# A change to a kernel

A Trainium2 kernel in raw Bass. Each change is traced through the code before it is run; then its result is given, and at the end why.

## The inputs

From the reference program:

~~~python
kernel_name = 'mk_conv_seq_d2_conv_nhwc128_r4_410a8e'
~~~

The reference program's inputs, by name, type and shape:

~~~text
x: float32 [1, 128, 128, 32]
L0_conv_ln1_w: float32 [32]
L0_conv_ln1_b: float32 [32]
L0_conv_left1: float32 [32, 32]
L0_conv_left2: float32 [32, 32]
L0_conv_right1: float32 [32, 32]
L0_conv_right2: float32 [32, 32]
L0_conv_ln2_w: float32 [32]
L0_conv_ln2_b: float32 [32]
L0_conv_out_w: float32 [32, 32]
L0_conv_gate: float32 [32, 32]
L1_conv_W_left: float32 [32, 32]
L1_conv_b_left: float32 [32]
L1_conv_W_right: float32 [32, 32]
L1_conv_b_right: float32 [32]
L1_conv_W_gate: float32 [32, 32]
L1_conv_b_gate: float32 [32]
L1_conv_W_eq: float32 [32, 32]
L1_conv_b_eq: float32 [32]
L1_conv_W_out: float32 [32, 32]
L1_conv_b_out: float32 [32]
L1_conv_ln_scale: float32 [32]
L1_conv_ln_bias: float32 [32]
~~~

## The kernel

This version passes the check below.

~~~python
import concourse.bass as bass
from concourse import mybir
from contextlib import ExitStack
P = 128
CH = 32
GRP = P // CH
CHUNKS = 8
SPC = P // CHUNKS
COLS = SPC * CH
BLK = COLS // P
EPS = 1e-5
MATS = ["left1", "right1", "left2", "right2", "gate0", "out0", "wleft", "weq", "wgate", "wright", "wout"]
VECS = ["ln1_w", "ln1_b", "ln2_w", "ln2_b", "b_left", "b_eq", "b_right", "b_gate", "b_out"]
ROWS = ["ln_scale", "ln_bias"]
SUMS1 = [(0, 8), (8, 16), (16, 32), (32, 48), (48, 64), (64, 96), (96, 112), (112, 128)]
ROOTS1 = [(0, 8), (8, 16), (16, 32), (32, 48), (48, 64), (64, 96), (96, 128)]
TURNS = [(0, 8), (8, 16)] + [(16 * n, 16 * n + 16) for n in range(1, 8)]
OWN_CENTRE = 1
WARM_UP = 10
SPLIT_FROM = 2
LOW_POOL = [2, 3]
LOW_DVE = [c for c in range(SPLIT_FROM, CHUNKS) if c not in LOW_POOL]
POOL_SQ = 5
FIRST2 = 3 * SPC
GATE0_BANK = [0, 1, 3, 4, 5, 6, 7, 3]
GATES_FIRST = 2
ROOTS3 = [(0, 2), (2, 4), (4, 6), (6, 7), (7, 8)]
ROOT3_AT = {5: 0, 7: 1, 9: 2}
SCALE_AT = {6: [0], 7: [1], 8: [2], 9: [3]}
BIAS_AT = {7: [0], 8: [1], 9: [2, 3]}
def holding(ranges, s):
    return next(n for n, (lo, hi) in enumerate(ranges) if lo <= s < hi)
def pair_layers(nc, x, weights, rows, out):
    fp32, fp32r = mybir.dt.float32, mybir.dt.float32r
    ALU, ACT, AX = mybir.AluOpType, mybir.ActivationFunctionType, mybir.AxisListType
    x_tok_dram = x[0].rearrange("s r c -> r s c")
    out_tok_dram = out[0].rearrange("s r c -> r s c")
    n_w = weights.shape[1]
    with ExitStack() as ctx:
        def sb(name, shape, dt=fp32):
            return ctx.enter_context(nc.sbuf_tensor(name, shape, dt))
        def sem(name):
            return ctx.enter_context(nc.semaphore(name))
        w_rep = sb("w_rep", [P, n_w])
        row_rep = sb("row_rep", [P, len(ROWS), CH])
        mask = sb("mask", [P, GRP, CH])
        ident = sb("ident", [P, P])
        centre_blk = sb("centre_blk", [P, P])
        lr_blk = sb("lr_blk", [P, GRP, 4, CH])
        lr_high = sb("lr_high", [P, GRP, 4, CH], fp32r)
        lr_low = sb("lr_low", [P, GRP, 4, CH], fp32r)
        gate0_blk = sb("gate0_blk", [P, P])
        out0_raw_blk = sb("out0_raw_blk", [P, P])
        out0_scaled = sb("out0_scaled", [P, CH])
        out0_blk = sb("out0_blk", [P, P])
        q_bias = sb("q_bias", [P, 1])
        leq = sb("leq", [P, CH])
        leq_blk = sb("leq_blk", [P, P])
        centre_scaled = sb("centre_scaled", [P, P])
        wout_scaled = sb("wout_scaled", [P, P])
        leq_bias = sb("leq_bias", [P, 1])
        gate1_bias = sb("gate1_bias", [P, 1])
        gate1_blk = sb("gate1_blk", [P, P])
        proj_high = sb("proj_high", [P, 2, P], fp32r)
        proj_low = sb("proj_low", [P, 2, P], fp32r)
        right_blk = sb("right_blk", [P, P])
        right_bias = sb("right_bias", [P, 1])
        wout_mean = sb("wout_mean", [P, 1])
        wout_c = sb("wout_c", [P, CH])
        wout_blk = sb("wout_blk", [P, P])
        x_tok = sb("x_tok", [P, P, CH])
        xc = sb("xc", [P, P, CH])
        sq = sb("sq", [P, P, CH])
        xnT = sb("xnT", [P, CHUNKS, COLS])
        xn_high = sb("xn_high", [P, 3, COLS], fp32r)
        xn_low = sb("xn_low", [P, 3, COLS], fp32r)
        sig_lr = sb("sig_lr", [P, 3, COLS])
        lr = sb("lr", [P, 2 * CH, P])
        p_sb = sb("p_sb", [P, CH, P])
        acc_p = sb("acc_p", [P, 4, P])
        acc_q = sb("acc_q", [P, 2, 4, P])
        gT = sb("gT", [P, CHUNKS, COLS])
        st = sb("st", [P, 3, P])
        sums1 = sb("sums1", [P, 4, P])
        std = sb("std", [P, 3, P])
        rstd = sb("rstd", [P, 3, P])
        eps = sb("eps", [P, 1])
        scratch = sb("scratch", [P, 1])
        t_tok = sb("t_tok", [P, 2, SPC, CH])
        tT = sb("tT", [P, 2, COLS])
        u = sb("u", [P, 2, COLS])
        x1T = sb("x1T", [P, 3, COLS])
        x1_high, x1_low = xn_high, xn_low
        x1_sum = sb("x1_sum", [P, CHUNKS, BLK])
        rsum = sb("rsum", [P, CHUNKS, BLK])
        sig1 = sb("sig1", [P, 2, COLS])
        o_a = sb("o_a", [P, 2, COLS])
        oT = sb("oT", [P, 2, COLS])
        p_sq = sq[:].rearrange("p s c -> p (s c)").rearrange("p (e s) -> p e s", s=P)
        y = lr[:, 0:CH, :].rearrange("p f s -> p (f s)").rearrange("p (s c) -> p s c", c=CH)
        yn = lr[:, CH:2 * CH, :].rearrange("p f s -> p (f s)").rearrange("p (s c) -> p s c", c=CH)
        bank = ctx.enter_context(nc.psum_tensor("bank", [P, 8, COLS], fp32))
        def vec(name):
            i = len(MATS) * CH + VECS.index(name)
            return w_rep[:, i:i + 1]
        def mat(name):
            i = MATS.index(name) * CH
            return w_rep[:, i:i + CH]
        x_in = [sem(f"x_in{b}") for b in range(len(SUMS1))]
        w_in, r_in, x_out = sem("w_in"), sem("r_in"), sem("x_out")
        zeroed, consts, blocks, centre_ready = sem("zeroed"), sem("consts"), sem("blocks"), sem("centre_ready")
        out0_scaled_ready, wprod, out0_ready = sem("out0_scaled_ready"), sem("wprod"), sem("out0_ready")
        wout_centred = sem("wout_centred")
        sum1, minus1, sumsq1, diff1 = sem("sum1"), sem("minus1"), sem("sumsq1"), sem("diff1")
        mean1, centred1_pool, squared1 = sem("mean1"), sem("centred1_pool"), sem("squared1")
        var1, root1, rstd1 = sem("var1"), sem("root1"), sem("rstd1")
        xn_ready, xn_pool = sem("xn_ready"), sem("xn_pool")
        lr_blk_ready, centre0 = sem("lr_blk_ready"), sem("centre0")
        step, eps_set, warm = sem("step"), sem("eps_set"), sem("warm")
        proj_split, x1_high_ready, x1_low_ready = sem("proj_split"), sem("x1_high_ready"), sem("x1_low_ready")
        lr_high_ready = sem("lr_high_ready")
        lr_split, xn_high_ready = sem("lr_split"), sem("xn_high_ready")
        xn_low_pool, xn_low_dve = sem("xn_low_pool"), sem("xn_low_dve")
        bo_ps, biases = sem("bo_ps"), sem("biases")
        xnT_ps, xnT_ready = sem("xnT_ps"), sem("xnT_ready")
        lr_ps, lr_sig, lr_ready = sem("lr_ps"), sem("lr_sig"), sem("lr_ready")
        tri_ps, p_ready, psq_ready = sem("tri_ps"), sem("p_ready"), sem("psq_ready")
        squares_pool, var2, root2, rstd2 = sem("squares_pool"), sem("var2"), sem("root2"), sem("rstd2")
        pool_step = sem("pool_step")
        g_ps, g_ready = sem("g_ps"), sem("g_ready")
        t0_ready, t_ready, tT_ps, tT_ready = sem("t0_ready"), sem("t_ready"), sem("tT_ps"), sem("tT_ready")
        q_ps, xT_ps, x1_ready = sem("q_ps"), sem("xT_ps"), sem("x1_ready")
        rs_ps, rs_ready, l_ps, g1_ps, sig1_ready = (
            sem("rs_ps"), sem("rs_ready"), sem("l_ps"), sem("g1_ps"), sem("sig1_ready"))
        oa_ready, oT_ready = sem("oa_ready"), sem("oT_ready")
        y_ps, y_ready, ysq_ready = sem("y_ps"), sem("y_ready"), sem("ysq_ready")
        var3, root3, rstd3 = sem("var3"), sem("root3"), sem("rstd3")
        out_scaled, ys_ps = sem("out_scaled"), sem("ys_ps")
        last_half, half_out = sem("last_half"), sem("half_out")
        scaled, final = sem("scaled"), sem("final")
        TT, Q, XT, L, G, RS, Y = 0, 1, 2, 3, 4, 5, 6
        SCALED = Q
        def low_bits(engine, c, done):
            return engine.tensor_tensor(xn_low[:, c % 3], xnT[:, c], xn_high[:, c % 3],
                                        ALU.subtract).then_inc(done, 1)
        block = ctx.enter_context(nc.Block())
        @block.sync
        def _(sp):
            for b, (lo, hi) in enumerate(SUMS1):
                sp.dma_start(x_tok[:, lo:hi, :], x_tok_dram[:, lo:hi, :]).then_inc(x_in[b], 16)
            for c in range(CHUNKS - 1):
                s = slice(c * SPC, (c + 1) * SPC)
                sp.wait_ge(final, c + 1)
                sp.dma_start(out_tok_dram[:, s, :], sq[:, s, :]).then_inc(x_out, 16)
            s = slice(P - SPC // 2, P)
            sp.wait_ge(last_half, 2)
            sp.dma_start(out_tok_dram[:, s, :], sq[:, s, :]).then_inc(x_out, 16)
            sp.wait_ge(x_out, 16 * CHUNKS)
        @block.gpsimd
        def _(pool):
            nc.gpsimd.memset(mask[:], 0.0).then_inc(zeroed, 1)
            nc.gpsimd.memset(ident[:], 0.0).then_inc(zeroed, 1)
            pool.wait_ge(zeroed, 2)
            nc.gpsimd.affine_select(out=ident[:], in_=ident[:], compare_op=ALU.not_equal, fill=1.0,
                                    base=0, pattern=[[-1, P]], channel_multiplier=1).then_inc(consts, 1)
            for g in range(GRP):
                pool.wait_ge(consts, 1 + g)
                nc.gpsimd.memset(mask[g * CH:(g + 1) * CH, g, :], 1.0).then_inc(consts, 1)
            def centre(b):
                lo, hi = SUMS1[b]
                pool.wait_ge(mean1, b + 1)
                nc.gpsimd.tensor_tensor(xc[:, lo:hi, :], x_tok[:, lo:hi, :],
                                        sums1[:, 0:1, lo:hi].rearrange("p a s -> p s a")
                                        .to_broadcast([P, hi - lo, CH]),
                                        ALU.subtract).then_inc(centred1_pool, 1)
            def normalise1(n):
                lo, hi = TURNS[n]
                pool.wait_ge(rstd1, holding(ROOTS1, lo) + 1)
                pool.wait_ge(centred1_pool, holding(SUMS1, lo) + 1 - OWN_CENTRE)
                nc.gpsimd.tensor_tensor(xc[:, lo:hi, :], xc[:, lo:hi, :],
                                        rstd[:, 0:1, lo:hi].rearrange("p a s -> p s a").to_broadcast([P, hi - lo, CH]),
                                        ALU.mult).then_inc(xn_pool, 1)
            def block_diagonal(dst, src):
                nc.gpsimd.tensor_tensor(dst.rearrange("p (g c) -> p g c", g=GRP),
                                        src.rearrange("p (a c) -> p a c", a=1).to_broadcast([P, GRP, CH]),
                                        mask[:], ALU.mult).then_inc(blocks, 1)
            def low(c):
                pool.wait_ge(xn_high_ready, c - SPLIT_FROM + 1)
                low_bits(nc.gpsimd, c, xn_low_pool)
            pool.wait_ge(consts, 5)
            pool.wait_ge(w_in, 16)
            nc.gpsimd.tensor_scalar(out0_scaled[:], mat("out0"), vec("ln2_w"), None, ALU.mult
                                    ).then_inc(out0_scaled_ready, 1)
            block_diagonal(out0_raw_blk[:], mat("out0"))
            nc.gpsimd.tensor_tensor(lr_blk[:],
                                    w_rep[:, 0:4 * CH].rearrange("p (a m c) -> p a m c", a=1, m=4)
                                    .to_broadcast([P, GRP, 4, CH]),
                                    mask[:].rearrange("p g (a c) -> p g a c", a=1).to_broadcast([P, GRP, 4, CH]),
                                    ALU.mult).then_inc(lr_blk_ready, 1)
            centre(1)
            for b in range(2, 6):
                centre(b)
                normalise1(b - 1)
            normalise1(5)
            normalise1(6)
            low(2)
            low(3)
            for b in (6, 7):
                centre(b)
            for n in (7, 8):
                normalise1(n)
            block_diagonal(gate0_blk[:], mat("gate0"))
            nc.gpsimd.tensor_tensor(leq[:], mat("wleft"), mat("weq"), ALU.add).then_inc(pool_step, 1)
            nc.gpsimd.tensor_tensor(leq_bias[:], vec("b_left"), vec("b_eq"), ALU.add).then_inc(pool_step, 1)
            pool.wait_ge(pool_step, 2)
            block_diagonal(leq_blk[:], leq[:])
            block_diagonal(gate1_blk[:], mat("wgate"))
            block_diagonal(right_blk[:], mat("wright"))
            pool.wait_ge(wout_centred, 1)
            block_diagonal(wout_blk[:], wout_c[:])
            pool.wait_ge(r_in, 16)
            pool.wait_ge(blocks, 6)
            for dst, blk in ((centre_scaled, centre_blk), (wout_scaled, wout_blk)):
                nc.gpsimd.tensor_tensor(dst[:].rearrange("p (g c) -> p g c", g=GRP),
                                        blk[:].rearrange("p (g c) -> p g c", g=GRP),
                                        row_rep[:, 0:1, :].to_broadcast([P, GRP, CH]), ALU.mult).then_inc(out_scaled, 1)
            for n, blk in enumerate((leq_blk, gate1_blk)):
                nc.gpsimd.tensor_copy(proj_high[:, n], blk[:]).then_inc(proj_split, 1)
            pool.wait_ge(proj_split, 2)
            for n, blk in enumerate((leq_blk, gate1_blk)):
                nc.gpsimd.tensor_tensor(proj_low[:, n], blk[:], proj_high[:, n],
                                        ALU.subtract).then_inc(proj_split, 1)
            for b in range(1, POOL_SQ):
                pool.wait_ge(psq_ready, b + 1)
                if b > 1:
                    pool.wait_ge(pool_step, 2 + b - 1)
                prev = p_sq[:, 0:4, :] if b == 1 else acc_q[:, 0]
                nc.gpsimd.tensor_tensor(acc_q[:, 0], prev, p_sq[:, 4 * b:4 * b + 4, :],
                                        ALU.add).then_inc(pool_step if b < POOL_SQ - 1 else squares_pool, 1)
            def normalise2(c):
                s = slice(c * SPC, (c + 1) * SPC)
                pool.wait_ge(rstd2, 1 if c * SPC < FIRST2 else 2)
                if c >= 2:
                    pool.wait_ge(tT_ps, c - 1)
                nc.gpsimd.tensor_tensor(t_tok[:, c % 2], p_sb[:, :, s].rearrange("p e s -> p s e"),
                                        rstd[:, 1:2, s].rearrange("p a s -> p s a").to_broadcast([P, SPC, CH]),
                                        ALU.mult).then_inc(t_ready, 1)
            def low1(c):
                pool.wait_ge(x1_high_ready, c + 1)
                if c >= 2:
                    pool.wait_ge(l_ps, c - 1)
                nc.gpsimd.tensor_tensor(x1_low[:, c % 2], x1T[:, c % 3], x1_high[:, c % 2],
                                        ALU.subtract).then_inc(x1_low_ready, 1)
            def times_right(c):
                pool.wait_ge(oa_ready, c + 1)
                pool.wait_ge(rs_ready, c // 2 + 1)
                if c >= 2:
                    pool.wait_ge(y_ps, c - 1)
                nc.gpsimd.tensor_tensor(oT[:, c % 2].rearrange("p (b k) -> p b k", b=BLK),
                                        o_a[:, c % 2].rearrange("p (b k) -> p b k", b=BLK),
                                        rsum[:, c:c + 1, :].rearrange("p a b -> p b a").to_broadcast([P, BLK, P]),
                                        ALU.mult).then_inc(oT_ready, 1)
            def bias3(c):
                s = slice(c * SPC, (c + 1) * SPC)
                pool.wait_ge(scaled, c + 1)
                nc.gpsimd.tensor_tensor(sq[:, s, :], yn[:, s, :], row_rep[:, 1:2, :].to_broadcast([P, SPC, CH]),
                                        ALU.add).then_inc(final, 1)
            normalise2(1)
            for i in range(CHUNKS + 2):
                if i >= 3 and i % 2:
                    times_right(i - 3)
                if 1 <= i - 1 < CHUNKS:
                    low1(i - 1)
                if i >= 3 and i % 2:
                    times_right(i - 2)
                if i + 2 < CHUNKS:
                    normalise2(i + 2)
                for c in BIAS_AT.get(i, []):
                    bias3(c)
            for c in range(4, CHUNKS - 1):
                bias3(c)
        @block.scalar
        def _(act):
            act.dma_start(w_rep[:], weights.rearrange("(a p) n -> a p n", a=1).to_broadcast([GRP, CH, n_w])
                          ).then_inc(w_in, 16)
            act.dma_start(row_rep[:], rows.rearrange("(a v) c -> a v c", a=1).to_broadcast([P, len(ROWS), CH])
                          ).then_inc(r_in, 16)
            def square1(b):
                lo, hi = SUMS1[b]
                act.wait_ge(x_in[b], 16)
                nc.scalar.activation(sq[:, lo:hi, :], x_tok[:, lo:hi, :], ACT.Square).then_inc(squared1, 1)
            def root(layer, lo, hi, done):
                nc.scalar.activation(std[:, layer, lo:hi], st[:, layer, lo:hi], ACT.Sqrt, scale=1.0 / CH,
                                     bias=eps[:]).then_inc(done, 1)
            def root1_of(b):
                lo, hi = ROOTS1[b]
                act.wait_ge(var1, holding(SUMS1, hi - 1) + 1)
                root(0, lo, hi, root1)
            def affine1(n):
                lo, hi = TURNS[n]
                c, cols = lo // SPC, slice(lo % SPC * CH, ((hi - 1) % SPC + 1) * CH)
                act.wait_ge(xnT_ps, n + 1)
                nc.scalar.activation(xnT[:, c, cols], bank[:, n % 2, cols], ACT.Identity, bias=vec("ln1_b"),
                                     scale=vec("ln1_w")).then_inc(xnT_ready, 1)
                if c >= SPLIT_FROM:
                    act.wait_ge(xnT_ready, n + 1)
                    nc.scalar.activation(xn_high[:, c % 3], xnT[:, c], ACT.Copy).then_inc(xn_high_ready, 1)
            def sigmoid_lr(c, h):
                j = 2 * c + h
                act.wait_ge(lr_ps, j + 1)
                if j >= 3:
                    act.wait_ge(lr_ready, j - 2)
                lo = 2 + 2 * (j % 3)
                src = bank[:, lo:lo + 2].rearrange("p b (s f) -> p (b s) f", f=4 * CH)
                nc.scalar.activation(sig_lr[:, j % 3].rearrange("p (s f) -> p s f", f=2 * CH),
                                     src[:, :, 0:2 * CH], ACT.Sigmoid).then_inc(lr_sig, 1)
            act.wait_ge(eps_set, 1)
            nc.scalar.activation(std[:, 0, 0:1], eps[:], ACT.Sqrt).then_inc(warm, 1)
            act.wait_ge(warm, 1)
            square1(0)
            square1(1)
            root1_of(0)
            square1(2)
            act.wait_ge(w_in, 16)
            affine1(0)
            root1_of(1)
            square1(3)
            root1_of(2)
            square1(4)
            affine1(1)
            root1_of(3)
            square1(5)
            act.wait_ge(lr_blk_ready, 1)
            nc.scalar.activation(lr_high[:], lr_blk[:], ACT.Copy).then_inc(lr_high_ready, 1)
            affine1(2)
            root1_of(4)
            square1(6)
            root1_of(5)
            for c in range(CHUNKS):
                sigmoid_lr(c, 0)
                if c == 0:
                    affine1(3)
                elif c < CHUNKS - 2:
                    affine1(c + 3)
                sigmoid_lr(c, 1)
                if c == 0:
                    square1(7)
                if c == 2:
                    root1_of(6)
            for b in range(8):
                act.wait_ge(tri_ps, b + 1)
                src = bank[:, b].rearrange("p (e s) -> p e s", e=4)
                nc.scalar.activation(p_sb[:, 4 * b:4 * b + 4, :], src, ACT.Copy).then_inc(p_ready, 1)
                nc.scalar.activation(p_sq[:, 4 * b:4 * b + 4, :], src, ACT.Square).then_inc(psq_ready, 1)
            def gate0(c):
                act.wait_ge(g_ps, c + 1)
                nc.scalar.activation(gT[:, c], bank[:, GATE0_BANK[c]], ACT.Sigmoid).then_inc(g_ready, 1)
            for c in range(GATES_FIRST):
                gate0(c)
            act.wait_ge(var2, 1)
            root(1, 0, FIRST2, root2)
            def evacuate_tT(c):
                act.wait_ge(tT_ps, c + 1)
                if c >= 2:
                    act.wait_ge(q_ps, c - 1)
                nc.scalar.activation(tT[:, c % 2], bank[:, TT], ACT.Copy).then_inc(tT_ready, 1)
            def high1(c):
                act.wait_ge(x1_ready, BLK * (c + 1))
                if c >= 2:
                    act.wait_ge(l_ps, c - 1)
                nc.scalar.activation(x1_high[:, c % 2], x1T[:, c % 3], ACT.Copy).then_inc(x1_high_ready, 1)
            def sums_of_right(m):
                act.wait_ge(rs_ps, m + 1)
                nc.scalar.activation(rsum[:, 2 * m:2 * m + 2].rearrange("p c b -> p (c b)"),
                                     bank[:, RS, 0:2 * BLK], ACT.Identity,
                                     bias=right_bias[:]).then_inc(rs_ready, 1)
            def gate1(c):
                act.wait_ge(g1_ps, c + 1)
                if c >= 2:
                    act.wait_ge(oa_ready, c - 1)
                nc.scalar.activation(sig1[:, c % 2], bank[:, G], ACT.Sigmoid, bias=gate1_bias[:]
                                     ).then_inc(sig1_ready, 1)
            def evacuate_y(c):
                s = slice(c * SPC, (c + 1) * SPC)
                src = bank[:, Y + c % 2].rearrange("p (s c) -> p s c", c=CH)
                act.wait_ge(y_ps, c + 1)
                nc.scalar.activation(sq[:, s, :], src, ACT.Square).then_inc(ysq_ready, 1)
                nc.scalar.activation(y[:, s, :], src, ACT.Copy).then_inc(y_ready, 1)
            def root3_of(b):
                act.wait_ge(var3, ROOTS3[b][1])
                root(2, ROOTS3[b][0] * SPC, ROOTS3[b][1] * SPC, root3)
            for i in range(CHUNKS + 3):
                if i < CHUNKS:
                    evacuate_tT(i)
                if i == 1:
                    act.wait_ge(var2, 2)
                    root(1, FIRST2, P, root2)
                    for c in range(GATES_FIRST, 4):
                        gate0(c)
                if i == 2:
                    for c in range(4, CHUNKS):
                        gate0(c)
                    act.wait_ge(biases, 3)
                if i >= 3 and i % 2 and i - 2 < CHUNKS:
                    sums_of_right((i - 3) // 2)
                if 0 <= i - 1 < CHUNKS:
                    high1(i - 1)
                if 0 <= i - 2 < CHUNKS:
                    gate1(i - 2)
                if i in ROOT3_AT:
                    root3_of(ROOT3_AT[i])
                if 0 <= i - 3 < CHUNKS:
                    evacuate_y(i - 3)
                if i in ROOT3_AT and i <= CHUNKS:
                    nc.scalar.activation(scratch[:], eps[:], ACT.Sigmoid)
            for b in range(len(ROOT3_AT), len(ROOTS3)):
                root3_of(b)
            s = slice(P - SPC, P - SPC // 2)
            act.wait_ge(last_half, 1)
            act.dma_start(out_tok_dram[:, s, :], sq[:, s, :]).then_inc(half_out, 16)
            act.wait_ge(half_out, 16)
        @block.vector
        def _(dve):
            steps = [0]
            def link(instruction):
                steps[0] += 1
                instruction.then_inc(step, 1)
                dve.wait_ge(step, steps[0])
            def add_x(b):
                lo, hi = SUMS1[b]
                dve.wait_ge(x_in[b], 16)
                nc.vector.tensor_reduce(sums1[:, 1, lo:hi], x_tok[:, lo:hi, :], AX.X, ALU.add).then_inc(sum1, 1)
            def mean(b):
                lo, hi = SUMS1[b]
                sums = sums1[:, 1, lo:hi]
                dve.wait_ge(sum1, b + 1)
                nc.vector.tensor_scalar(sums1[:, 0, lo:hi], sums, 1.0 / CH, None, ALU.mult).then_inc(mean1, 1)
                nc.vector.scalar_tensor_tensor(out=sums1[:, 2, lo:hi], in0=sums, scalar=-1.0 / CH, in1=sums,
                                               op0=ALU.mult, op1=ALU.mult).then_inc(minus1, 1)
            def add_squares(b):
                lo, hi = SUMS1[b]
                dve.wait_ge(squared1, b + 1)
                nc.vector.tensor_reduce(sums1[:, 3, lo:hi], sq[:, lo:hi, :], AX.X, ALU.add).then_inc(sumsq1, 1)
            def difference(first, last):
                lo, hi = SUMS1[first][0], SUMS1[last][1]
                dve.wait_ge(minus1, last + 1)
                dve.wait_ge(sumsq1, last + 1)
                nc.vector.tensor_tensor(st[:, 0, lo:hi], sums1[:, 3, lo:hi], sums1[:, 2, lo:hi],
                                        ALU.add).then_inc(diff1, last + 1 - first)
            def variance1(first, last):
                lo, hi = SUMS1[first][0], SUMS1[last][1]
                dve.wait_ge(diff1, last + 1)
                nc.vector.tensor_scalar(st[:, 0, lo:hi], st[:, 0, lo:hi], 0.0, None,
                                        ALU.max).then_inc(var1, last + 1 - first)
            def inverse1(b):
                lo, hi = ROOTS1[b]
                dve.wait_ge(root1, b + 1)
                nc.vector.reciprocal(rstd[:, 0, lo:hi], std[:, 0, lo:hi]).then_inc(rstd1, 1)
            def multiply_lr(c, h):
                j = 2 * c + h
                s = slice(c * SPC + h * SPC // 2, c * SPC + (h + 1) * SPC // 2)
                lo = 2 + 2 * (j % 3)
                src = bank[:, lo:lo + 2].rearrange("p b (s f) -> p (b s) f", f=4 * CH)
                dve.wait_ge(lr_sig, j + 1)
                nc.vector.tensor_tensor(lr[:, :, s].rearrange("p f s -> p s f"), src[:, :, 2 * CH:4 * CH],
                                        sig_lr[:, j % 3].rearrange("p (s f) -> p s f", f=2 * CH),
                                        ALU.mult).then_inc(lr_ready, 1)
            nc.vector.memset(eps[:], EPS).then_inc(eps_set, 1)
            dve.wait_ge(consts, 5)
            nc.vector.scalar_tensor_tensor(out=centre_blk[:], in0=mask[:].rearrange("p g c -> p (g c)"),
                                           scalar=-1.0 / CH, in1=ident[:], op0=ALU.mult,
                                           op1=ALU.add).then_inc(centre_ready, 1)
            add_x(0)
            mean(0)
            add_squares(0)
            difference(0, 0)
            variance1(0, 0)
            lo, hi = SUMS1[0]
            dve.wait_ge(mean1, 1)
            nc.vector.tensor_tensor(xc[:, lo:hi, :], x_tok[:, lo:hi, :],
                                    sums1[:, 0:1, lo:hi].rearrange("p a s -> p s a").to_broadcast([P, hi - lo, CH]),
                                    ALU.subtract).then_inc(centre0, 1)
            add_x(1)
            inverse1(0)
            mean(1)
            dve.wait_ge(centre0, 1)
            dve.wait_ge(rstd1, 1)
            nc.vector.tensor_tensor(xc[:, lo:hi, :], xc[:, lo:hi, :],
                                    rstd[:, 0:1, lo:hi].rearrange("p a s -> p s a").to_broadcast([P, hi - lo, CH]),
                                    ALU.mult).then_inc(xn_ready, 1)
            add_squares(1)
            add_x(2)
            difference(1, 1)
            mean(2)
            variance1(1, 1)
            add_squares(2)
            inverse1(1)
            difference(2, 2)
            dve.wait_ge(wprod, 1)
            nc.vector.tensor_tensor(out0_blk[:].rearrange("p (g c) -> p g c", g=GRP),
                                    bank[:, 7, 0:CH].rearrange("p (a c) -> p a c", a=1).to_broadcast([P, GRP, CH]),
                                    mask[:], ALU.mult).then_inc(out0_ready, 1)
            variance1(2, 2)
            nc.vector.tensor_copy(q_bias[:], bank[:, 7, CH:CH + 1]).then_inc(out0_ready, 1)
            add_x(3)
            inverse1(2)
            mean(3)
            add_squares(3)
            add_x(4)
            difference(3, 3)
            mean(4)
            variance1(3, 3)
            add_squares(4)
            inverse1(3)
            difference(4, 4)
            add_x(5)
            variance1(4, 4)
            mean(5)
            add_squares(5)
            inverse1(4)
            difference(5, 5)
            dve.wait_ge(lr_high_ready, 1)
            variance1(5, 5)
            nc.vector.tensor_tensor(lr_low[:], lr_blk[:], lr_high[:], ALU.subtract).then_inc(lr_split, 1)
            inverse1(5)
            for c in range(CHUNKS):
                multiply_lr(c, 0)
                if c + 2 in LOW_DVE:
                    dve.wait_ge(xn_high_ready, c + 2 - SPLIT_FROM + 1)
                    low_bits(nc.vector, c + 2, xn_low_dve)
                if c == 1:
                    add_x(6)
                    add_x(7)
                    mean(6)
                    mean(7)
                multiply_lr(c, 1)
                if c == 1:
                    add_squares(6)
                    add_squares(7)
                    difference(6, 7)
                    variance1(6, 7)
                if c == 2:
                    inverse1(6)
                    dve.wait_ge(w_in, 16)
                    link(nc.vector.tensor_reduce(wout_mean[:], mat("wout"), AX.X, ALU.add))
                    link(nc.vector.tensor_scalar(wout_mean[:], wout_mean[:], 1.0 / CH, None, ALU.mult))
                    nc.vector.tensor_scalar(wout_c[:], mat("wout"), wout_mean[:], None, ALU.subtract
                                            ).then_inc(wout_centred, 1)
            dve.wait_ge(bo_ps, 1)
            dve.wait_ge(blocks, 5)
            nc.vector.tensor_tensor(leq_bias[:], leq_bias[:], bank[:, 1, 0:1], ALU.subtract).then_inc(biases, 1)
            nc.vector.tensor_tensor(gate1_bias[:], vec("b_gate"), bank[:, 1, 1:2], ALU.subtract).then_inc(biases, 1)
            link(nc.vector.tensor_tensor(right_bias[:], vec("b_right"), bank[:, 1, 2:3], ALU.subtract))
            nc.vector.tensor_scalar(right_bias[:], right_bias[:], float(P), None, ALU.mult).then_inc(biases, 1)
            def tick(instruction):
                steps[0] += 1
                instruction.then_inc(step, 1)
                return steps[0]
            for b in range(1, 7):
                dve.wait_ge(p_ready, b + 1)
                prev = p_sb[:, 0:4, :] if b == 1 else acc_p[:]
                link(nc.vector.tensor_tensor(acc_p[:], prev, p_sb[:, 4 * b:4 * b + 4, :], ALU.add))
                if b > POOL_SQ:
                    dve.wait_ge(psq_ready, b + 1)
                    prev = p_sq[:, 4 * POOL_SQ:4 * POOL_SQ + 4, :] if b == POOL_SQ + 1 else acc_q[:, 1]
                    link(nc.vector.tensor_tensor(acc_q[:, 1], prev, p_sq[:, 4 * b:4 * b + 4, :], ALU.add))
            def add_last_p(s):
                return tick(nc.vector.tensor_tensor(acc_p[:, :, s], acc_p[:, :, s], p_sb[:, 28:32, s], ALU.add))
            def variance2(s, p):
                q = tick(nc.vector.tensor_tensor(acc_q[:, 1, :, s], acc_q[:, 1, :, s], p_sq[:, 28:32, s], ALU.add))
                dve.wait_ge(step, p)
                p = tick(nc.vector.tensor_tensor(acc_p[:, 0:2, s], acc_p[:, 0:2, s], acc_p[:, 2:4, s], ALU.add))
                dve.wait_ge(step, q)
                q = tick(nc.vector.tensor_tensor(acc_q[:, 0, :, s], acc_q[:, 0, :, s], acc_q[:, 1, :, s], ALU.add))
                dve.wait_ge(step, p)
                p = tick(nc.vector.tensor_tensor(acc_p[:, 0, s], acc_p[:, 0, s], acc_p[:, 1, s], ALU.add))
                dve.wait_ge(step, q)
                q = tick(nc.vector.tensor_tensor(acc_q[:, 0, 0:2, s], acc_q[:, 0, 0:2, s], acc_q[:, 0, 2:4, s],
                                                 ALU.add))
                dve.wait_ge(step, p)
                p = tick(nc.vector.tensor_tensor(acc_p[:, 1, s], acc_p[:, 0, s], acc_p[:, 0, s], ALU.mult))
                dve.wait_ge(step, q)
                q = tick(nc.vector.tensor_tensor(acc_q[:, 0, 0, s], acc_q[:, 0, 0, s], acc_q[:, 0, 1, s], ALU.add))
                dve.wait_ge(step, q)
                link(nc.vector.scalar_tensor_tensor(out=st[:, 1, s], in0=acc_p[:, 1, s], scalar=-1.0 / CH,
                                                    in1=acc_q[:, 0, 0, s], op0=ALU.mult, op1=ALU.add))
                nc.vector.tensor_scalar(st[:, 1, s], st[:, 1, s], 0.0, None, ALU.max).then_inc(var2, 1)
            first, rest = slice(0, FIRST2), slice(FIRST2, P)
            dve.wait_ge(p_ready, 8)
            p = add_last_p(first)
            dve.wait_ge(psq_ready, 8)
            dve.wait_ge(squares_pool, 1)
            variance2(first, p)
            p = add_last_p(rest)
            dve.wait_ge(root2, 1)
            nc.vector.reciprocal(rstd[:, 1, first], std[:, 1, first]).then_inc(rstd2, 1)
            dve.wait_ge(rstd2, 1)
            nc.vector.tensor_tensor(t_tok[:, 0], p_sb[:, :, 0:SPC].rearrange("p e s -> p s e"),
                                    rstd[:, 1:2, 0:SPC].rearrange("p a s -> p s a").to_broadcast([P, SPC, CH]),
                                    ALU.mult).then_inc(t0_ready, 1)
            variance2(rest, p)
            def residual0(c):
                dve.wait_ge(q_ps, c + 1)
                dve.wait_ge(g_ready, c + 1)
                link(nc.vector.scalar_tensor_tensor(out=u[:, c % 2], in0=bank[:, Q], scalar=q_bias[:], in1=gT[:, c],
                                                    op0=ALU.add, op1=ALU.mult))
                dve.wait_ge(xT_ps, c + 1)
                if c >= 3:
                    dve.wait_ge(y_ps, c - 2)
                for j in range(BLK):
                    b = slice(j * P, (j + 1) * P)
                    nc.vector.scalar_tensor_tensor(out=x1T[:, c % 3, b], in0=bank[:, XT, b], scalar=vec("b_out"),
                                                   in1=u[:, c % 2, b], op0=ALU.add, op1=ALU.add,
                                                   accum_out=x1_sum[:, c, j:j + 1]).then_inc(x1_ready, 1)
            def gated1(c):
                dve.wait_ge(l_ps, c + 1)
                dve.wait_ge(sig1_ready, c + 1)
                if c >= 2:
                    dve.wait_ge(oT_ready, c - 1)
                nc.vector.scalar_tensor_tensor(out=o_a[:, c % 2], in0=bank[:, L], scalar=leq_bias[:],
                                               in1=sig1[:, c % 2], op0=ALU.add, op1=ALU.mult).then_inc(oa_ready, 1)
            def variance3(c):
                s = slice(c * SPC, (c + 1) * SPC)
                dve.wait_ge(ysq_ready, c + 1)
                nc.vector.tensor_reduce(st[:, 2, s], sq[:, s, :], AX.X, ALU.add).then_inc(var3, 1)
            def inverse3(b):
                lo, hi = ROOTS3[b][0] * SPC, ROOTS3[b][1] * SPC
                dve.wait_ge(root3, b + 1)
                nc.vector.reciprocal(rstd[:, 2, lo:hi], std[:, 2, lo:hi]).then_inc(rstd3, 1)
            def scale3(c):
                s = slice(c * SPC, (c + 1) * SPC)
                dve.wait_ge(rstd3, holding(ROOTS3, c) + 1)
                dve.wait_ge(y_ready, c + 1)
                link(nc.vector.tensor_tensor(yn[:, s, :], y[:, s, :],
                                             rstd[:, 2:3, s].rearrange("p a s -> p s a").to_broadcast([P, SPC, CH]),
                                             ALU.mult))
                nc.vector.tensor_tensor(yn[:, s, :], yn[:, s, :], row_rep[:, 0:1, :].to_broadcast([P, SPC, CH]),
                                        ALU.mult).then_inc(scaled, 1)
            def normalise3(c, lo, hi):
                dve.wait_ge(ys_ps, c - CHUNKS + 3)
                src = bank[:, SCALED + c % 2].rearrange("p (s c) -> p s c", c=CH)[:, lo - c * SPC:hi - c * SPC, :]
                nc.vector.tensor_tensor(yn[:, lo:hi, :], src,
                                        rstd[:, 2:3, lo:hi].rearrange("p a s -> p s a").to_broadcast([P, hi - lo, CH]),
                                        ALU.mult).then_inc(scaled, 1)
            dve.wait_ge(out0_ready, 2)
            for i in range(CHUNKS + 2):
                if 0 <= i - 1 < CHUNKS:
                    residual0(i - 1)
                if i == 1:
                    dve.wait_ge(x1_high_ready, 1)
                    nc.vector.tensor_tensor(x1_low[:, 0], x1T[:, 0], x1_high[:, 0], ALU.subtract
                                            ).then_inc(x1_low_ready, 1)
                    dve.wait_ge(root2, 2)
                    nc.vector.reciprocal(rstd[:, 1, rest], std[:, 1, rest]).then_inc(rstd2, 1)
                if i <= CHUNKS:
                    for c in SCALE_AT.get(i, []):
                        scale3(c)
                if 0 <= i - 4 < CHUNKS:
                    variance3(i - 4)
                if 0 <= i - 2 < CHUNKS:
                    gated1(i - 2)
                if i > CHUNKS:
                    for c in SCALE_AT.get(i, []):
                        scale3(c)
                if i in ROOT3_AT:
                    inverse3(ROOT3_AT[i])
            scale3(4)
            variance3(6)
            scale3(5)
            inverse3(3)
            variance3(7)
            dve.wait_ge(rstd3, len(ROOTS3) - 1)
            normalise3(6, 6 * SPC, 7 * SPC)
            inverse3(4)
            lo = (CHUNKS - 1) * SPC
            dve.wait_ge(rstd3, len(ROOTS3))
            for h in (lo, lo + SPC // 2):
                normalise3(7, h, h + SPC // 2)
            for n, h in enumerate((lo, lo + SPC // 2)):
                dve.wait_ge(scaled, CHUNKS + n)
                nc.vector.tensor_tensor(sq[:, h:h + SPC // 2, :], yn[:, h:h + SPC // 2, :],
                                        row_rep[:, 1:2, :].to_broadcast([P, SPC // 2, CH]), ALU.add
                                        ).then_inc(last_half, 1)
        @block.tensor
        def _(pe):
            def transpose_xn(n):
                lo, hi = TURNS[n]
                if n < OWN_CENTRE:
                    pe.wait_ge(xn_ready, n + 1)
                else:
                    pe.wait_ge(xn_pool, n + 1 - OWN_CENTRE)
                if n >= 2:
                    pe.wait_ge(xnT_ready, n - 1)
                for s in range(lo, hi, GRP):
                    k = s % SPC * CH
                    last = nc.tensor.transpose(bank[:, n % 2, k:k + P],
                                               xc[:, s:s + GRP, :].rearrange("p s c -> p (s c)"), ident[:])
                last.then_inc(xnT_ps, 1)
            def project_lr(c, h):
                j = 2 * c + h
                pe.wait_ge(xnT_ready, holding(TURNS, 8 * j) + 1)
                if j >= 3:
                    pe.wait_ge(lr_ready, j - 2)
                if j == 2 * SPLIT_FROM:
                    pe.wait_ge(lr_split, 1)
                if c in LOW_POOL:
                    pe.wait_ge(xn_low_pool, LOW_POOL.index(c) + 1)
                elif c in LOW_DVE:
                    pe.wait_ge(xn_low_dve, LOW_DVE.index(c) + 1)
                for n in range(2):
                    if j == 1 and n == 1:
                        transpose_xn(2)
                    k = 2 * h + n
                    b, cols = 2 + 2 * (j % 3) + n, slice(k * P, (k + 1) * P)
                    if c < SPLIT_FROM:
                        last = nc.tensor.matmul(bank[:, b], xnT[:, c, cols],
                                                lr_blk[:].rearrange("p g m c -> p (g m c)"), start=True, stop=True)
                        continue
                    high, low = (w[:].rearrange("p g m c -> p (g m c)") for w in (lr_high, lr_low))
                    nc.tensor.matmul(bank[:, b], xn_high[:, c % 3, cols], high, start=True, stop=False)
                    nc.tensor.matmul(bank[:, b], xn_high[:, c % 3, cols], low, start=False, stop=False)
                    last = nc.tensor.matmul(bank[:, b], xn_low[:, c % 3, cols], high, start=False, stop=True)
                last.then_inc(lr_ps, 1)
            pe.wait_ge(consts, 5)
            for _ in range(WARM_UP):
                nc.tensor.matmul(bank[:, 6, 0:P], ident[:], ident[:], start=True, stop=True)
            pe.wait_ge(centre_ready, 1)
            pe.wait_ge(out0_scaled_ready, 1)
            nc.tensor.matmul(bank[:, 7, 0:CH], centre_blk[:], out0_scaled[:], start=True, stop=True)
            pe.wait_ge(blocks, 1)
            nc.tensor.matmul(bank[:, 7, CH:CH + 1], out0_raw_blk[:], vec("ln2_b"), start=True, stop=True
                             ).then_inc(wprod, 1)
            transpose_xn(0)
            pe.wait_ge(lr_blk_ready, 1)
            for c in range(CHUNKS):
                if c == 1:
                    pe.wait_ge(out0_ready, 2)
                project_lr(c, 0)
                if c == 0:
                    transpose_xn(1)
                elif c < CHUNKS - 2:
                    transpose_xn(c + 3)
                project_lr(c, 1)
                if c == 0:
                    transpose_xn(3)
            pe.wait_ge(blocks, 6)
            pe.wait_ge(xnT_ready, len(TURNS))
            for n, blk in enumerate((leq_blk, gate1_blk, right_blk)):
                last = nc.tensor.matmul(bank[:, 1, n:n + 1], blk[:], vec("b_out"), start=True, stop=True)
            last.then_inc(bo_ps, 1)
            pe.wait_ge(lr_ready, 2 * CHUNKS)
            for e in range(CH):
                if e == 4:
                    pe.wait_ge(biases, 3)
                last = nc.tensor.matmul(bank[:, e // 4, (e % 4) * P:(e % 4 + 1) * P], lr[:, e, :], lr[:, CH + e, :],
                                        start=True, stop=True)
                if e % 4 == 3:
                    last.then_inc(tri_ps, 1)
            def project_gate0(c):
                b = GATE0_BANK[c]
                pe.wait_ge(psq_ready, b + 1)
                if b in GATE0_BANK[:c]:
                    pe.wait_ge(g_ready, GATE0_BANK.index(b) + 1)
                nc.tensor.matmul(bank[:, b], gate0_blk[:], xnT[:, c], start=True, stop=True).then_inc(g_ps, 1)
            def transpose_x(c):
                if c:
                    pe.wait_ge(x1_ready, BLK * c)
                else:
                    pe.wait_ge(psq_ready, XT + 1)
                for j in range(BLK):
                    s = c * SPC + j * GRP
                    last = nc.tensor.transpose(bank[:, XT, j * P:(j + 1) * P],
                                               x_tok[:, s:s + GRP, :].rearrange("p s c -> p (s c)"), ident[:])
                last.then_inc(xT_ps, 1)
            for c in range(6):
                project_gate0(c)
                if c == 3:
                    transpose_x(0)
            def transpose_t(c):
                if c == 0:
                    pe.wait_ge(t0_ready, 1)
                else:
                    pe.wait_ge(t_ready, c)
                pe.wait_ge(tT_ready, c) if c else pe.wait_ge(g_ready, TT + 1)
                for j in range(BLK):
                    last = nc.tensor.transpose(bank[:, TT, j * P:(j + 1) * P],
                                               t_tok[:, c % 2, j * GRP:(j + 1) * GRP, :].rearrange("p s c -> p (s c)"),
                                               ident[:])
                last.then_inc(tT_ps, 1)
            def project_q(c):
                pe.wait_ge(tT_ready, c + 1)
                if c:
                    pe.wait_ge(x1_ready, BLK * (c - 1) + 1)
                else:
                    pe.wait_ge(g_ready, Q + 1)
                nc.tensor.matmul(bank[:, Q], out0_blk[:], tT[:, c % 2], start=True, stop=True).then_inc(q_ps, 1)
                if c:
                    transpose_x(c)
            def project_sums(m):
                pe.wait_ge(x1_ready, 2 * BLK * (m + 1))
                pe.wait_ge(rs_ready, m) if m else pe.wait_ge(g_ready, GATE0_BANK.index(RS) + 1)
                nc.tensor.matmul(bank[:, RS, 0:2 * BLK], right_blk[:],
                                 x1_sum[:, 2 * m:2 * m + 2].rearrange("p c b -> p (c b)"), start=True, stop=True
                                 ).then_inc(rs_ps, 1)
            def project_split(c, b, n, done):
                nc.tensor.matmul(bank[:, b], proj_high[:, n], x1_high[:, c % 2], start=True, stop=False)
                nc.tensor.matmul(bank[:, b], proj_low[:, n], x1_high[:, c % 2], start=False, stop=False)
                pe.wait_ge(x1_low_ready, c + 1)
                nc.tensor.matmul(bank[:, b], proj_high[:, n], x1_low[:, c % 2], start=False, stop=True
                                 ).then_inc(done, 1)
            def project_1(c):
                pe.wait_ge(x1_high_ready, c + 1)
                if c:
                    pe.wait_ge(sig1_ready, c)
                else:
                    pe.wait_ge(proj_split, 4)
                project_split(c, G, 1, g1_ps)
                if c:
                    pe.wait_ge(oa_ready, c)
                else:
                    pe.wait_ge(g_ready, CHUNKS)
                project_split(c, L, 0, l_ps)
            def centre_y(c):
                b = Y + c % 2
                if c >= 2:
                    pe.wait_ge(y_ready, c - 1)
                elif c == 0:
                    pe.wait_ge(g_ready, CHUNKS)
                for j in range(BLK):
                    k = slice(j * P, (j + 1) * P)
                    nc.tensor.matmul(bank[:, b, k], x1T[:, c % 3, k], centre_blk[:], start=j == 0, stop=False,
                                     skip_group_check=True)
            def project_y(c):
                b = Y + c % 2
                pe.wait_ge(oT_ready, c + 1)
                for j in range(BLK):
                    k = slice(j * P, (j + 1) * P)
                    last = nc.tensor.matmul(bank[:, b, k], oT[:, c % 2, k], wout_blk[:], start=False,
                                            stop=j == BLK - 1, skip_group_check=True)
                last.then_inc(y_ps, 1)
            def project_scaled(c):
                for n, (lhs, rhs) in enumerate(((x1T[:, c % 3], centre_scaled), (oT[:, c % 2], wout_scaled))):
                    for j in range(BLK):
                        k = slice(j * P, (j + 1) * P)
                        last = nc.tensor.matmul(bank[:, SCALED + c % 2, k], lhs[:, k], rhs[:],
                                                start=n == 0 and j == 0, stop=n == 1 and j == BLK - 1,
                                                skip_group_check=True)
                last.then_inc(ys_ps, 1)
            for i in range(CHUNKS + 3):
                if i < CHUNKS:
                    transpose_t(i)
                if i == 0:
                    project_gate0(6)
                if 0 <= i - 1 < CHUNKS:
                    project_q(i - 1)
                if i == 2:
                    project_gate0(7)
                if i >= 3 and i % 2 and i - 2 < CHUNKS:
                    project_sums((i - 3) // 2)
                if 0 <= i - 3 < CHUNKS:
                    centre_y(i - 3)
                if 0 <= i - 2 < CHUNKS:
                    project_1(i - 2)
                if 0 <= i - 3 < CHUNKS:
                    project_y(i - 3)
            pe.wait_ge(out_scaled, 2)
            pe.wait_ge(x1_ready, BLK * CHUNKS)
            project_scaled(CHUNKS - 2)
            project_scaled(CHUNKS - 1)
def kernel(**inputs):
    import numpy as _np
    import concourse.bacc as _bacc
    from concourse import mybir as _mybir
    from concourse.bass_utils import run_bass_kernel_spmd as _run
    a = {k: _np.asarray(v) for k, v in inputs.items()}
    mats = [a["L0_conv_" + n] for n in ("left1", "right1", "left2", "right2", "gate", "out_w")]
    mats += [a["L1_conv_W_" + n] for n in ("left", "eq", "gate", "right", "out")]
    vecs = [a["L0_conv_" + n] for n in ("ln1_w", "ln1_b", "ln2_w", "ln2_b")]
    vecs += [a["L1_conv_b_" + n] for n in ("left", "eq", "right", "gate", "out")]
    rows = [a["L1_conv_ln_scale"], a["L1_conv_ln_bias"]]
    arrays = {
        "in_x": _np.ascontiguousarray(a["x"]),
        "in_weights": _np.concatenate(mats + [v[:, None] for v in vecs], axis=1),
        "in_rows": _np.stack(rows),
    }
    nc = _bacc.Bacc("TRN2", target_bir_lowering=False, num_devices=1)
    args = [nc.dram_tensor(n, v.shape, _mybir.dt.from_np(v.dtype), kind="ExternalInput").ap()
            for n, v in arrays.items()]
    args.append(nc.dram_tensor("out", a["x"].shape, _mybir.dt.float32, kind="ExternalOutput").ap())
    pair_layers(nc, *args)
    r = _run(nc, [arrays], core_ids=[0])
    return r.results[0]["out"]
~~~

## The check

Each version is built for the chip and then run in the instruction-level simulator with its race detector on. The run must end, and the outputs must be finite and agree with the reference within bounds. A version can fail by a data race, a semaphore race, a deadlock, NaN or inf, wrong values, a read of memory that it has not written, or a refusal by the build. The simulator fills memory that was never written with NaN and refuses most reads of bytes that still belong to an earlier tile.

## Change 1, to the kernel above

~~~diff
--- before.py
+++ after.py
@@ -269,7 +269,7 @@
             for i in range(CHUNKS + 2):
                 if i >= 3 and i % 2:
                     times_right(i - 3)
-                if 1 <= i - 1 < CHUNKS:
+                if 0 <= i - 1 < CHUNKS:
                     low1(i - 1)
                 if i >= 3 and i % 2:
                     times_right(i - 2)
@@ -395,10 +395,10 @@
                 if i == 1:
                     act.wait_ge(var2, 2)
                     root(1, FIRST2, P, root2)
-                    for c in range(GATES_FIRST, 4):
+                    for c in range(GATES_FIRST, 5):
                         gate0(c)
                 if i == 2:
-                    for c in range(4, CHUNKS):
+                    for c in range(5, CHUNKS):
                         gate0(c)
                     act.wait_ge(biases, 3)
                 if i >= 3 and i % 2 and i - 2 < CHUNKS:
@@ -558,12 +558,13 @@
                 return steps[0]
             for b in range(1, 7):
                 dve.wait_ge(p_ready, b + 1)
+                if b > 1:
+                    dve.wait_ge(step, p)
                 prev = p_sb[:, 0:4, :] if b == 1 else acc_p[:]
-                link(nc.vector.tensor_tensor(acc_p[:], prev, p_sb[:, 4 * b:4 * b + 4, :], ALU.add))
-                if b > POOL_SQ:
-                    dve.wait_ge(psq_ready, b + 1)
-                    prev = p_sq[:, 4 * POOL_SQ:4 * POOL_SQ + 4, :] if b == POOL_SQ + 1 else acc_q[:, 1]
-                    link(nc.vector.tensor_tensor(acc_q[:, 1], prev, p_sq[:, 4 * b:4 * b + 4, :], ALU.add))
+                p = tick(nc.vector.tensor_tensor(acc_p[:], prev, p_sb[:, 4 * b:4 * b + 4, :], ALU.add))
+            dve.wait_ge(psq_ready, 7)
+            q = tick(nc.vector.tensor_tensor(acc_q[:, 1], p_sq[:, 4 * POOL_SQ:4 * POOL_SQ + 4, :],
+                                             p_sq[:, 4 * POOL_SQ + 4:4 * POOL_SQ + 8, :], ALU.add))
             def add_last_p(s):
                 return tick(nc.vector.tensor_tensor(acc_p[:, :, s], acc_p[:, :, s], p_sb[:, 28:32, s], ALU.add))
             def variance2(s, p):
@@ -587,8 +588,10 @@
                 nc.vector.tensor_scalar(st[:, 1, s], st[:, 1, s], 0.0, None, ALU.max).then_inc(var2, 1)
             first, rest = slice(0, FIRST2), slice(FIRST2, P)
             dve.wait_ge(p_ready, 8)
+            dve.wait_ge(step, p)
             p = add_last_p(first)
             dve.wait_ge(psq_ready, 8)
+            dve.wait_ge(step, q)
             dve.wait_ge(squares_pool, 1)
             variance2(first, p)
             p = add_last_p(rest)
@@ -647,9 +650,6 @@
                 if 0 <= i - 1 < CHUNKS:
                     residual0(i - 1)
                 if i == 1:
-                    dve.wait_ge(x1_high_ready, 1)
-                    nc.vector.tensor_tensor(x1_low[:, 0], x1T[:, 0], x1_high[:, 0], ALU.subtract
-                                            ).then_inc(x1_low_ready, 1)
                     dve.wait_ge(root2, 2)
                     nc.vector.reciprocal(rstd[:, 1, rest], std[:, 1, rest]).then_inc(rstd2, 1)
                 if i <= CHUNKS:
~~~

### Trace

1. Hunks in diff order.
- Pool loop: the `low1` guard goes from `1 <= i - 1` to `0 <= i - 1`, so Pool runs `low1(0)` at i=1. It touches `x1_low[:, 0]`, `x1T[:, 0]`, `x1_high[:, 0]`, `x1_low_ready`.
- Scalar loop: `gate0(4)` moves from i==2 to i==1. It touches bank 5, `gT[:, 4]`, `g_ps`, `g_ready`.
- Vector sums: `link` becomes `tick` plus a later wait for `acc_p`; the one `acc_q[:, 1]` sum moves out of the loop.
- Vector before `add_last_p(first)` and `variance2`: waits on `step` at p and q are added.
- Vector i==1: the wait on `x1_high_ready` and the `x1_low[:, 0]` subtraction are removed.

2. Who does `low1`, and how often? Pool i runs 0..9. At i=0, i-1 = -1, none. At i=1, `low1(0)`; i=2, `low1(1)`; i=8, `low1(7)`; i=9 gives 8, none. That is eight increments of `x1_low_ready`, all from Pool. Previously Vector gave one and Pool seven. PE waits `x1_low_ready >= c + 1`, at most 8. The count closes, with a single incrementing engine.

3. Are the operands of `low1(0)` written? `low1(0)` waits `x1_high_ready >= 1`. Scalar's `high1(0)` waits `x1_ready >= 4`, the four residual pieces of `x1T[:, 0]`, and then writes `x1_high[:, 0]`. Both reads are ordered. The operands are SBUF, with equal partitions; no PSUM is touched, which matters because the Trainium skill's PSUM page bars GpSimd from it.

4. Is the write to `x1_low[:, 0]` clear of older users? It aliases `xn_low[:, 0]`, written by Pool for c=3 and by Vector for c=6, and read by PE in `project_lr(6, ...)`. PE waited on `xn_low_dve` before reading. `x1_high_ready` 1 depends on `x1_ready`, which depends on `q_ps` and `xT_ps`, which PE issues after all of `project_lr`. The Trainium skill's TensorE page says matmuls complete in program order. So the old reads and writes precede the Pool write.

5. Are later overwrites ordered after Pool's reads? `low1(2)` and `high1(2)` wait `l_ps >= 1`; `project_1(0)` waited `x1_low_ready >= 1` before incrementing it. `residual0(3)` rewrites `x1T[:, 0]` after `y_ps >= 1`; PE issues `project_y(0)` at i=3, after `project_1(0)` at i=2. Both close.

6. Does the earlier blocking of Pool make a cycle? Pool: `normalise2(1)`, `normalise2(2)` at i=0, then `low1(0)`, `normalise2(3)`. `low1(0)` needs Scalar's `high1(0)` at i=1. Scalar there first needs `tT_ps` 2, `var2` 2 and `g_ps` 5.
- `tT_ps` 2 needs `t_ready` 1, from `normalise2(1)`, and `tT_ready` 1.
- `var2` 2 comes from Vector before its final loop.
- `x1_ready` 4 needs `q_ps` 1, `xT_ps` 1, `g_ready` 1; `project_q(0)` follows `transpose_t(1)` and needs `tT_ready` 1.
None of these needs `normalise2(3)`. PE's first use of `t_ready` 3 is `transpose_t(3)` at i=3. `normalise2(3)` has 3*16 = 48, not below `FIRST2` = 48, so it waits `rstd2` 2, which Vector gives at i=1 after `root2` 2; Scalar's root precedes `high1(0)`. No cycle.
A middle trip: Pool i=3 runs `times_right(0)`, `low1(2)`, `times_right(1)`, as before.

7. `gate0(4)` at i==1. It waits `g_ps >= 5`. PE runs `project_gate0(0..5)` before its loop; c=4 uses bank 5 and waits `psq_ready >= 6`, already met by Scalar's eight evacuations. So it cannot block. Ranges are 2,3,4 then 5,6,7; the order of `g_ps`/`g_ready` counts is kept. `project_gate0(7)` waits `g_ready >= 3`, given by `gate0(2)` at i==1. RS, bank 5, is written by `project_sums(0)` after `g_ready >= GATE0_BANK.index(5) + 1 = 5`. G is bank 4, written by `project_1(0)` after `x1_high_ready` 1, and `gate0(3)` still precedes `high1(0)` on Scalar's strict FIFO. L waits `g_ready >= 8`. No bank conflict.

8. The `acc_p` chain. Let S be `steps[0]` on entry. b=1: tick gives p=S+1, writing `acc_p` from `p_sb[:, 0:4]` and `[4:8]`. b=2: waits `p_ready` 3 and step S+1, then p=S+2. b=6: waits S+5, then p=S+6. Every read of `acc_p` follows a wait on its write, which matters because the VectorE page says the pipeline drain alone does not make same-engine read-after-write safe. `p` is not used at b=1 because of `if b > 1`.

9. The `acc_q` sum. The old branch ran only at b=6: `p_sq[:, 20:24]` plus `[:, 24:28]`. The new lines read `4 * POOL_SQ` = 20..24 and 24..28 after `psq_ready >= 7`, so the same data; q=S+7. Pool's chain covers 0..20, and `variance2` adds 28:32. The total is unchanged.

10. Next waits. `dve.wait_ge(step, p)` is S+6, before `add_last_p(first)`, which becomes S+8. Then `step >= q` = S+7 before `variance2`, whose first add (S+9) reads `acc_q[:, 1]`. Could S+8 satisfy the S+7 wait early? Both increments come from Vector, which the TensorE page lists as strict FIFO, so value S+7 cannot be reached without the S+7 instruction. `add_last_p(rest)` reads columns written at S+6; `variance2(rest)` follows waits already passed on S+7. The names `p` and `q` are locals of the block and parameters of `variance2`, with no clash.

11. What did the removed Vector wait also protect? It implied `x1_ready` 4, so residual pieces of c=0 were complete before later Vector work. `residual0(2)` rewrites `u[:, 0]`: it waits `q_ps >= 3`, and `project_q(2)` waited `x1_ready >= 5`, so the four c=0 reads are complete. `residual0(1)` uses `u[:, 1]` and `x1T[:, 1]`. `rstd[:, 1, rest]` is guarded by `root2` 2. `gT` reads have their own `g_ready` wait. Nothing is left bare.

12. `p_sq` aliases `sq`, which Scalar's `evacuate_y` rewrites. Scalar waited `var2` 2, which follows the step waits covering the moved `acc_q` read and the Pool squares. This closes too.

13. Weighing: no fault was met. The riskiest access is Pool's new write of `x1_low[:, 0]` before PE's `project_split(0, ...)`; `pe.wait_ge(x1_low_ready, c + 1)` and `pool.wait_ge(x1_high_ready, c + 1)` close it. The forecast is a pass.

Verdict before the run: it passes the check (chance of passing: 95 in 100).

### Result

The version passed the check.

## Why change 1 passed

A near version failed with a semaphore race:

~~~text
SemaphoreRace: Pool (I-178) increments semaphore 138:x1_low_ready from 1 to 2 and is not ordered after PE (I-1228)'s wait for it >= 1, which can be met by DVE (I-785) (incremented it to 1) and also by this update: on hardware the wait may pass after either.
~~~

From that version to this one:

~~~diff
--- before.py
+++ after.py
@@ -270,5 +270,5 @@
                 if i >= 3 and i % 2:
                     times_right(i - 3)
-                if 1 <= i - 1 < CHUNKS:
+                if 0 <= i - 1 < CHUNKS:
                     low1(i - 1)
                 if i >= 3 and i % 2:
@@ -559,10 +559,11 @@
             for b in range(1, 7):
                 dve.wait_ge(p_ready, b + 1)
+                if b > 1:
+                    dve.wait_ge(step, p)
                 prev = p_sb[:, 0:4, :] if b == 1 else acc_p[:]
-                link(nc.vector.tensor_tensor(acc_p[:], prev, p_sb[:, 4 * b:4 * b + 4, :], ALU.add))
-                if b > POOL_SQ:
-                    dve.wait_ge(psq_ready, b + 1)
-                    prev = p_sq[:, 4 * POOL_SQ:4 * POOL_SQ + 4, :] if b == POOL_SQ + 1 else acc_q[:, 1]
-                    link(nc.vector.tensor_tensor(acc_q[:, 1], prev, p_sq[:, 4 * b:4 * b + 4, :], ALU.add))
+                p = tick(nc.vector.tensor_tensor(acc_p[:], prev, p_sb[:, 4 * b:4 * b + 4, :], ALU.add))
+            dve.wait_ge(psq_ready, 7)
+            q = tick(nc.vector.tensor_tensor(acc_q[:, 1], p_sq[:, 4 * POOL_SQ:4 * POOL_SQ + 4, :],
+                                             p_sq[:, 4 * POOL_SQ + 4:4 * POOL_SQ + 8, :], ALU.add))
             def add_last_p(s):
                 return tick(nc.vector.tensor_tensor(acc_p[:, :, s], acc_p[:, :, s], p_sb[:, 28:32, s], ALU.add))
@@ -588,6 +589,8 @@
             first, rest = slice(0, FIRST2), slice(FIRST2, P)
             dve.wait_ge(p_ready, 8)
+            dve.wait_ge(step, p)
             p = add_last_p(first)
             dve.wait_ge(psq_ready, 8)
+            dve.wait_ge(step, q)
             dve.wait_ge(squares_pool, 1)
             variance2(first, p)
@@ -650,8 +653,4 @@
                     dve.wait_ge(root2, 2)
                     nc.vector.reciprocal(rstd[:, 1, rest], std[:, 1, rest]).then_inc(rstd2, 1)
-                if i == 2:
-                    dve.wait_ge(x1_high_ready, 1)
-                    nc.vector.tensor_tensor(x1_low[:, 0], x1T[:, 0], x1_high[:, 0], ALU.subtract
-                                            ).then_inc(x1_low_ready, 1)
                 if i <= CHUNKS:
                     for c in SCALE_AT.get(i, []):
~~~

The place most likely to break is PE's `pe.wait_ge(x1_low_ready, c + 1)` with c = 0: the value 1 must mean that `x1_low[:, 0]` is written.

In the near version two engines increment that semaphore. DVE makes the c = 0 subtraction under `if i == 2:`, after `residual0(1)`, while Pool starts at `low1(1)`. `residual0(1)` raises `x1_ready` to 8, which lets `high1(1)` raise `x1_high_ready` to 2 and releases `low1(1)`. Nothing orders Pool's increment after DVE's or after PE's wait, so either can meet PE's wait for 1. The message names exactly this: Pool I-178, DVE I-785 and PE I-1228.

The passing version deletes the DVE subtraction, and `if 0 <= i - 1 < CHUNKS:` gives all eight increments to Pool in the order c = 0 to 7. The Trainium skill's TensorE page calls the GpSimdE queue strict FIFO, so the first increment is the one for c = 0. `pool.wait_ge(x1_high_ready, c + 1)` orders its inputs.

The kernel before the change also used two engines. There the DVE subtraction stood at `i == 1`, ahead of `residual0(1)`, so the `x1_ready` counts that release `low1(1)` came after it on DVE's in-order queue.

The rule behind the message: an increment that a wait does not count, but that can meet it instead, must be ordered after that wait or after the increments that it counts.

On a chip. No chip run of this version is shown, and a pass in the simulator leaves that open.

The trace in hindsight. The forecast was right. Step 2 decided it: eight increments of `x1_low_ready`, "with a single incrementing engine". It did not say why two engines were dangerous; the near run shows that. Step 10 has a slip: "`p` and `q` are locals of the block and parameters of `variance2`". The signature is `variance2(s, p)`, so `q` is only a local there; the no-clash conclusion stands. These counts recompute: `x1_low_ready` 8, `g_ready` 3 and 5, S+6, S+7 and S+8. The pass settles, in the simulator, the no-cycle argument of step 6 and the moved `step` waits of steps 8 to 10. No step rested on left-out lines.

To carry over. When one iteration of a counted handoff moves to another engine or to a later loop trip, check that each increment the consumer's wait does not count is ordered after that wait or after the increments that it counts. Giving all the increments to one in-order queue closes that question here.
